# A change to a kernel

A Trainium2 kernel in raw Bass. Each change is traced through the code before it is run; then its result is given, and at the end why.

## The inputs

From the reference program:

~~~python
kernel_name = 'mk_adaln_attn_ffn_d2_seqx_r8_6e4ce1'
~~~

The reference program's inputs, by name, type and shape:

~~~text
x: float32 [8, 256, 128]
cond_1024: float32 [8, 128]
L0_cond_WQ_w: float32 [128, 1024]
L0_cond_WQ_b: float32 [1024]
L0_cond_WK_w: float32 [128, 1024]
L0_cond_WK_b: float32 [1024]
L0_cond_WV_w: float32 [128, 1024]
L0_cond_WV_b: float32 [1024]
L0_cond_WO_w: float32 [1024, 128]
L0_cond_WO_b: float32 [128]
L0_attn_Wqkv: float32 [128, 3072]
L0_attn_Wout: float32 [1024, 128]
L0_attn_bout: float32 [128]
L0_cond2_W_ir: float32 [128, 128]
L0_cond2_W_iz: float32 [128, 128]
L0_cond2_W_in: float32 [128, 128]
L0_cond2_b_ir: float32 [128]
L0_cond2_b_iz: float32 [128]
L0_cond2_b_in: float32 [128]
L0_cond2_W_hr: float32 [128, 128]
L0_cond2_W_hz: float32 [128, 128]
L0_cond2_W_hn: float32 [128, 128]
L0_cond2_b_hn: float32 [128]
L0_ffn_router_w: float32 [8, 128]
L0_ffn_W1: float32 [8, 128, 512]
L0_ffn_b1: float32 [8, 512]
L0_ffn_W2: float32 [8, 512, 128]
L0_ffn_b2: float32 [8, 128]
L1_cond_W: float32 [128, 256]
L1_cond_b: float32 [128]
L1_cond_alpha: float32 [128]
L1_attn_w_q12: float32 [128, 256]
L1_attn_w_k12: float32 [128, 256]
L1_attn_w_v: float32 [128, 128]
L1_attn_lambda_q1: float32 [128]
L1_attn_lambda_k1: float32 [128]
L1_attn_lambda_q2: float32 [128]
L1_attn_lambda_k2: float32 [128]
L1_cond2_weight: float32 [128, 128]
L1_ffn_gate_w: float32 [8, 128]
L1_ffn_wg: float32 [8, 512, 128]
L1_ffn_wu: float32 [8, 512, 128]
L1_ffn_wd: float32 [8, 128, 512]
~~~

## The kernel

This version passes the check below. Parts that the changes do not touch are left out, as marked.

~~~python
from contextlib import ExitStack
import concourse.bass as bass
from concourse import mybir
F32 = mybir.dt.float32
BF16 = mybir.dt.bfloat16
I32 = mybir.dt.int32
ACT = mybir.ActivationFunctionType
ALU = mybir.AluOpType
AX = mybir.AxisListType
P = 128
B, T, D = 8, 256, 128
TOK = B * T
NBLK = TOK // P
HEADS, HD = 16, 64
INNER = HEADS * HD
NC = INNER // P
# ... lines 17 to 33 left out
    def sb(name, shape, dt=F32):
        return ctx.enter_context(nc.sbuf_tensor(name, shape, dt))
    n.sb = sb
# ... lines 37 to 63 left out
def setup(nc, n, a, wq, wk, wv, wo):
# ... lines 65 to 68 left out
    with ExitStack() as local:
# ... lines 70 to 77 left out
        with nc.Block() as block:
# ... lines 79 to 117 left out
            def _(pe):
                pe.wait_ge(ident_done, 1)
                for _ in range(3):
                    nc.tensor.matmul(turn[1][:, :, :], n.ident[:, :], n.ident[:, :].unsqueeze(1).broadcast_to([P, 4, P]),
# ... lines 122 to 131 left out
def local_attention(nc, n, a, yB, wq, wk, wv, wo, wqkv, wout):
    J = 3
    GB = 2
    W = GB * T
    NG = B // GB
    STEPS = NG * NC
    LAG = NC + 2
    NK = LAG + 2
    R = 32
    HR = HEADS
    SCALE = float(HD) ** -0.5
    with ExitStack() as local:
        def sb(name, shape, dt=F32):
            return local.enter_context(nc.sbuf_tensor(name, shape, dt))
        def ps(name, shape, dt=F32):
            return local.enter_context(nc.psum_tensor(name, shape, dt))
# ... lines 148 to 151 left out
        pick = sb("pick", [2 * 3 * HR, J, NC, 2, HD], BF16)
# ... lines 153 to 160 left out
        qb = [sb(f"qb{i}", [P, W]) for i in range(3)]
        kb = sb("kb", [P, NK, GB, T + 2])
        prod = [sb(f"prod{i}", [P, J, W]) for i in range(2)]
        sc_sb = sb("sc_sb", [P, W])
# ... lines 165 to 169 left out
        probT = sb("probT", [2 * 3 * HR, 2, W], BF16)
        p0T = sb("p0T", [HEADS, W])
        term = [sb(f"term{i}", [P, J, W]) for i in range(2)]
        pair = [sb(f"pair{i}", [P, W]) for i in range(2)]
        pj = [ps(f"pj{i}", [P, W]) for i in range(2)]
        bc = [ps(f"bc{i}", [P, W]) for i in range(2)]
        sc = ps("sc", [P, W])
        y_ps = ps("y_ps", [P, W])
        tok = ps("tok", [P, W])
        tr = ps("tr", [2 * 3 * HR, 2, W], BF16)
# ... lines 180 to 191 left out
        with nc.Block() as block:
            @block.sync
            def _(sp):
                sp.dma_start(wqkv[:, :], a["L0_attn_Wqkv"]).then_inc(n.load_linear, 16)
                sp.dma_start(wout[:, :, :], a["L0_attn_Wout"].rearrange("(c p) d -> p c d", p=P)).then_inc(n.load_linear, 16)
                for i, key in enumerate(("L0_cond2_W_ir", "L0_cond2_W_iz", "L0_cond2_W_in",
                                         "L0_cond2_W_hr", "L0_cond2_W_hz", "L0_cond2_W_hn")):
                    sp.dma_start(n.gru_w[:, i, :], a[key]).then_inc(n.load_later, 16)
                for i, key in enumerate(("L0_cond2_b_hn", "L0_cond2_b_ir", "L0_cond2_b_iz", "L0_cond2_b_in")):
# ... lines 201 to 207 left out
            def _(pool):
                pool.memset(pick[:, :, :, :, :], 0.0).then_inc(const_a, 1)
                done = 1
                for j in range(J):
                    for part in range(3):
                        pool.wait_ge(const_a, done)
                        pool.affine_select(out=pick[:, j, :, :, :], in_=pick[:, j, :, :, :], compare_op=ALU.not_equal,
                                           fill=1.0, base=-HR * part - 3 * HR * (j % 2), pattern=[[-2, NC], [-1, 2], [0, HD]],
# ... lines 216 to 218 left out
            def _(pe):
                nc.tensor.matmul(y_ps[:, :], n.ident[:, :], n.ident[:, :].unsqueeze(1).broadcast_to([P, 4, P]), start=True, stop=True)
                pe.wait_ge(n.load_local, 64)
                for i, w in enumerate((wk, wv)):
# ... lines 223 to 226 left out
                def project(s, i):
                    if s >= STEPS:
                        return
                    g, c = divmod(s, NC)
                    k = 2 * s + i
                    if k >= 2:
                        pe.wait_ge(proj_kept, k - 1)
                    w = (wq, wk)[i]
                    nc.tensor.matmul(pj[k % 2][:, :], w[:, P * c:P * c + P], n.xB[:, W * g:W * g + W],
                                     start=True, stop=True).then_inc(proj_done, 1)
                def turn_wq(half):
                    for i in range(4):
                        c = 4 * half + i
                        mm = nc.tensor.transpose(bc[half][:, P * i:P * i + P], wq[:, P * c:P * c + P], n.ident[:, :])
# ... lines 241 to 254 left out
                def turn_cond_values(half):
                    if half == 0:
                        pe.wait_ge(wav_kept, 1)
                        pe.wait_ge(wq_kept, 2)
                    for i in range(4):
                        b = 4 * half + i
                        mm = nc.tensor.transpose(bc[half][0:HEADS, P * i:P * i + P], wavT[:, b, :], n.ident[:, :])
# ... lines 262 to 268 left out
                def scores(s, j):
                    if s >= STEPS:
                        return
                    g, c = divmod(s, NC)
# ... lines 273 to 310 left out
                def spread_probs(u, j):
                    if not 0 <= u < STEPS:
                        return
                    g, c = divmod(u, NC)
# ... lines 315 to 325 left out
                def project_out(u):
                    if not 0 <= u < STEPS:
                        return
                    g, c = divmod(u, NC)
# ... lines 330 to 344 left out
                project(0, 0)
                project(0, 1)
                turn_wq(0)
                project(1, 0)
                turn_wq(1)
                project(1, 1)
                pe.wait_ge(cond_split, 2)
                pe.wait_ge(const_done, 2)
                for s in range(STEPS + LAG + 1):
                    u = s - LAG
                    project(s + 2, 0)
                    if s % NC == 2 and 1 <= s // NC <= NG:
                        project(s + 2, 1)
# ... lines 358 to 361 left out
                    else:
                        spread_probs(u, 0)
                        project(s + 2, 1)
# ... lines 365 to 376 left out
                    if s % NC == 0 and 1 <= s // NC <= NG:
# ... lines 378 to 384 left out
            def _(act):
# ... lines 386 to 401 left out
                def keep_wq(half):
                    act.wait_ge(wq_turned, half + 1)
                    nc.scalar.activation(wqT[:, 4 * half:4 * half + 4, :].rearrange("p c d -> p (c d)"), bc[half][:, :],
                                         ACT.Copy).then_inc(wq_kept, 1)
                def keep_cond_values(half):
                    act.wait_ge(av_turned, half + 1)
                    nc.scalar.activation(av_wo[:, 4 * half:4 * half + 4, :].rearrange("p b d -> p (b d)"),
                                         bc[half][0:HEADS, :], ACT.Copy).then_inc(av_kept, 1)
# ... lines 410 to 430 left out
                def keep_y(g):
                    act.wait_ge(y_part, NC * (g + 1))
                    nc.scalar.activation(yB[:, W * g:W * g + W], y_ps[:, :], ACT.Identity,
# ... lines 434 to 438 left out
                for s in range(STEPS + LAG + 1):
                    after, at = divmod(s, NC)
                    if at == 0 and 1 <= after <= NG:
                        keep_scores(after - 1)
                    if at == 2 and 1 <= after <= NG:
# ... lines 444 to 449 left out
                    if at == 0 and 1 <= after <= NG:
# ... lines 451 to 454 left out
            def _(dve):
# ... lines 456 to 466 left out
                for h in range(2):
                    last = nc.vector.memset(headsel[HD * h:HD * h + HD, R + h:R + h + 1], 1.0)
                last.then_inc(const_done, 1)
                dve.wait_ge(cond_proj, 2)
                for i, (dst, b0) in enumerate(((akT, bk0), (avT, bv0))):
                    src = pj[i][:, 0:NC * B].rearrange("p (c b) -> p c b", b=B)
                    bias = n.cols[:, b0:b0 + NC].unsqueeze(2).broadcast_to([P, NC, B])
                    nc.vector.tensor_tensor(dst[:, :, :], src, bias, ALU.add).then_inc(cond_kept, 1)
                dve.wait_ge(cond_kept, 2)
                for dst, src, scale in ((akZ, akT, SCALE), (avZ, avT, 1.0)):
                    for h in range(2):
                        at = slice(HD * h, HD * h + HD)
                        last = nc.vector.tensor_scalar(dst[at, :, :, h], src[at, :, :], scale, None, ALU.mult)
                    last.then_inc(cond_split, 1)
                def product(s):
# ... lines 482 to 488 left out
                    q = qb[s % 3][:, :].rearrange("p (b t) -> p b t", b=GB).unsqueeze(1).broadcast_to([P, J, GB, T])
# ... lines 490 to 495 left out
                def keep_cond_keys():
                    dve.wait_ge(gq_done, 1)
                    for dst, src in ((gq[:, :, :], tok[:, 0:P]), (grow[:, :, :], tok[0:1, P:2 * P])):
                        last = nc.vector.tensor_copy(dst[:, :, 0:HR].rearrange("p b (c h) -> p b c h", h=2),
                                                     src.rearrange("p (c b h) -> p b c h", b=B, h=2))
                    last.then_inc(gq_kept, 1)
# ... lines 502 to 509 left out
                def soft_shift(g):
                    dve.wait_ge(soft, 9 * g + 1)
                    flat = tok[:, :].rearrange("p (i j e) -> p i j e", j=J + 1, e=R)[:, :, :, 0:HR]
                    nc.vector.tensor_tensor(s_sh[:, :, :, :], flat, s_max[:, :, :].unsqueeze(2).broadcast_to(wide),
# ... lines 514 to 518 left out
                def soft_reciprocal(g):
                    dve.wait_ge(soft, 9 * g + 3)
                    nc.vector.reciprocal(s_rec[:, :, :], s_sum[:, :, :]).then_inc(soft, 1)
                def soft_scale(g):
# ... lines 523 to 526 left out
                    nc.vector.tensor_tensor(prob[:, :, :, :], s_exp[:, :, 1:J + 1, :],
                                            s_rec[:, :, :].unsqueeze(2).broadcast_to([P, 4, J, HR]), ALU.mult).then_inc(soft, 1)
# ... lines 529 to 561 left out
                for s in range(STEPS + LAG + 1):
                    u = s - LAG
                    after, at = divmod(s, NC)
                    g = after - 1 if 1 <= after <= NG else None
# ... lines 566 to 580 left out
                        part_high(g)
                    if s == 1:
                        keep_cond_products()
                    if s == 2:
                        keep_cond_keys()
                    if s == 3:
                        keep_cond_bias()
                    if g is not None and at == 0:
                        soft_max(g)
                    weighted(u, 2)
                    if split:
                        part_rest(g)
                        part_middle(g)
                    if g is not None and at == 0:
                        soft_shift(g)
                    pair_terms(u)
                    if split:
                        part_last(g)
                        part_low(g)
def linear_attention(nc, n, yB, wqkv, wout):
    SEG = T // P
    EPS = 1e-6
    PIECES = 12
    ELU = 8
    W = P + 2
    GROUPS = ((0, 1, 2), (3, 4, 5), (6, 7))
    NG = len(GROUPS)
    with ExitStack() as local:
        def sb(name, shape, dt=F32):
            return local.enter_context(nc.sbuf_tensor(name, shape, dt))
        def ps(name, shape):
            return local.enter_context(nc.psum_tensor(name, shape, F32))
        def sem(name):
            return local.enter_context(nc.semaphore(name))
        kk = [sb(f"kk{i}", [P, SEG, INNER]) for i in range(2)]
        vv = [sb(f"vv{i}", [P, SEG, NC, 2, HD + 1]) for i in range(2)]
# ... lines 617 to 630 stand in the diff
        elu_done = sem("l_elu"); v_kept = sem("l_v"); kv_done = sem("l_kv"); kv_kept = sem("l_kv_kept")
        att_done = sem("l_att"); rec_step = sem("l_rec"); normed = sem("l_normed")
        turned = sem("l_turned"); turned_kept = sem("l_turned_kept"); out_done = sem("l_out"); added = sem("l_added")
        def kind(i):
            if i >= ELU:
                return "v", i - ELU
            return ("k", "q")[i // 2 % 2], 2 * (i // 4) + i % 2
        def elu_target(b, i):
            what, j = kind(i)
            if what == "k":
                return kk[b % 2][:, j // 2, 512 * (j % 2):512 * (j % 2) + 512]
            return qq[b % 2][:, 2 * j:2 * j + 2, :].rearrange("p c t -> p (c t)")
        bias_high = sb("bias_high", [2 * SPLIT + E, 4, P], BF16)
        bias_rest = sb("bias_rest", [2 * SPLIT + E, 4, P])
        bias_split = sem("bias_split")
        with nc.Block() as block:
            @block.gpsimd
            def _(pool):
                pool.wait_ge(n.load_later, n.later_loads)
                done = 0
                for width, count, at in ((1, 4, 0), (E, 1, 4)):
                    for part in range(3):
                        rows = slice(SPLIT * part, SPLIT * part + width)
                        value = n.gru_b[rows, :, :] if at == 0 else n.b2[rows, :].unsqueeze(1)
                        high, rest = bias_high[rows, 0:count, :], bias_rest[rows, 0:count, :]
                        for _ in range(part):
                            pool.tensor_copy(high, value).then_inc(bias_split, 1)
                            done += 1
                            pool.wait_ge(bias_split, done)
                            pool.tensor_tensor(rest, value, high, ALU.subtract).then_inc(bias_split, 1)
                            done += 1
                            pool.wait_ge(bias_split, done)
                            value = rest
                        pool.tensor_copy(n.bias_parts[rows, at:at + count, :], value).then_inc(bias_split, 1)
                        done += 1
            @block.tensor
            def _(pe):
                pe.wait_ge(n.load_linear, 32)
                def project(b, i):
                    if b >= B:
                        return
                    g = PIECES * b + i
                    if g >= 2:
                        pe.wait_ge(piece_kept, g - 1)
                    what, j = kind(i)
                    if what == "q":
                        for c in range(2):
                            c0 = (2 * j + c) * P
                            mm = nc.tensor.matmul(pj[g % 2][:, T * c:T * c + T], wqkv[:, c0:c0 + P],
                                                  yB[:, T * b:T * b + T], start=True, stop=True)
                    else:
                        at = T * b + P * (j // 2)
                        c0 = INNER * (1 if what == "k" else 2) + 512 * (j % 2)
                        mm = nc.tensor.matmul(pj[g % 2][:, :], yB[:, at:at + P], wqkv[:, c0:c0 + 512],
                                              start=True, stop=True)
                    mm.then_inc(proj_done, 1)
                def key_values(b, j):
                    g = 2 * b + j
                    if g >= 2:
                        pe.wait_ge(kv_kept, g - 1)
                    for k in range(NC // 2):
                        c = NC // 2 * j + k
                        for i in range(SEG):
                            for h in range(2):
                                at = P * c + HD * h
                                mm = nc.tensor.matmul(kv_ps[j][HD * h:HD * h + HD, k, :], kk[b % 2][:, i, at:at + HD],
# ... lines 697 to 714 stand in the diff
                        c = 4 * half + k
                        mm = nc.tensor.transpose(t_ps[:, k, :], heads[:, i, P * c:P * c + P], n.ident[:, :])
                    mm.then_inc(turned, 1)
                def outputs(b):
                    pe.wait_ge(turned_kept, 4 * (b + 1))
                    if b >= 1:
                        pe.wait_ge(added, b)
                    for c in range(NC):
                        mm = nc.tensor.matmul(out_ps[:, :], wout[:, c, :], headsT[:, c, :], start=(c == 0), stop=(c == NC - 1))
                    mm.then_inc(out_done, 1)
                pe.wait_ge(const, 1)
                for i in range(PIECES):
                    project(0, i)
                for b in range(B):
                    pe.wait_ge(elu_done, ELU * (b + 1))
                    pe.wait_ge(v_kept, 4 * (b + 1))
                    for i in range(2):
# ... lines 732 to 752 stand in the diff
            def _(act):
                act.wait_ge(const, 1)
                def keep(b, i):
                    if b >= B:
                        return
                    g = PIECES * b + i
                    act.wait_ge(proj_done, g + 1)
                    if i >= ELU:
                        j = i - ELU
                        if b >= 2:
                            act.wait_ge(kv_done, 2 * (b - 1))
                        out = vv[b % 2][:, j // 2, 4 * (j % 2):4 * (j % 2) + 4, :, 0:HD]
                        nc.scalar.activation(out, pj[g % 2][:, :].rearrange("p (c h f) -> p c h f", h=2, f=HD), ACT.Copy).then_inc(piece_kept, 1)
                        act.wait_ge(piece_kept, g + 1)
                        act.sem_inc(v_kept, 1)
                        return
                    e = ELU * b + i
                    if e >= 2:
                        act.wait_ge(elu_done, e - 1)
                    nc.scalar.activation(ex[e % 2][:, :], pj[g % 2][:, :], ACT.Exp).then_inc(elu_in, 1)
                    nc.scalar.activation(rl[e % 2][:, :], pj[g % 2][:, :], ACT.Relu).then_inc(elu_in, 1)
                    act.wait_ge(elu_in, 2 * (e + 1))
                    act.sem_inc(piece_kept, 1)
                def keep_turned(b, j):
                    i, half = divmod(j, 2)
                    act.wait_ge(turned, 4 * b + j + 1)
                    if b >= 1 and j == 0:
                        act.wait_ge(out_done, b)
                    nc.scalar.activation(headsT[:, 4 * half:4 * half + 4, P * i:P * i + P], t_ps[:, :, :],
                                         ACT.Copy).then_inc(turned_kept, 1)
                for i in range(PIECES):
                    keep(0, i)
                for b in range(B):
                    for i in range(6):
                        keep(b + 1, i)
                    keep_turned(b, 0)
                    keep(b + 1, 6)
                    keep_turned(b, 1)
                    keep(b + 1, 7)
                    keep(b + 1, 8)
                    keep_turned(b, 2)
                    keep(b + 1, 9)
                    keep_turned(b, 3)
                    keep(b + 1, 10)
                    keep(b + 1, 11)
            @block.vector
# ... lines 799 to 805 stand in the diff
                        return
                    g = ELU * b + e
                    dve.wait_ge(elu_in, 2 * (g + 1))
# ... lines 809 to 841 stand in the diff
                    x = n.xT[:, :].rearrange("p (t b) -> p b t", b=B)[:, b]
                    nc.vector.scalar_tensor_tensor(x, out_ps[:, :], n.cols[:, bout:bout + 1], n.xB[:, T * b:T * b + T],
                                                   ALU.add, ALU.add).then_inc(added, 1)
                for e in range(ELU):
                    elu(0, e)
                for b in range(B):
                    keep_key_values(b, 0)
# ... lines 849 to 857 stand in the diff
    GROUPS = T // G
    JOBS = GROUPS * E
    HALVES = 2 * JOBS
    STEPS = HALVES + 4
    FREE = G - 1
    SEG = T // P
    FILL = 5
    BURST = 23
    IN_SCAN = (GROUPS - 1) * (G - 1)
    EARLY, MIDDLE, LATE = 2, 4, 2
    b10, b20, r0 = ROWS["b1"][0], ROWS["b2_0"][0], ROWS["router"][0]
    assert IN_SCAN % 2 == 1
    def expert_step(s):
        return (s // G - 1) * (G - 1) + s % G if s >= G and s % G != FREE else None
    with ExitStack() as local:
        def sb(name, shape, dt=F32):
            return local.enter_context(nc.sbuf_tensor(name, shape, dt))
        def sem(name):
            return local.enter_context(nc.semaphore(name))
        def bank(name, stack=local):
            return stack.enter_context(nc.psum_tensor(name, [P, 512], F32))
        h_bank, y_bank, turn = [bank("gh_ps0")], [bank("gy_ps0")], bank("g_turn")
        slot = [turn[:, P * i:P * i + P] for i in range(4)]
        hid = [sb(f"ghid{i}", [P, NF, P]) for i in range(2)]
        diff, y0 = sb("g_diff", [P, D]), sb("g_y0", [P, D])
        top, mark, first_e, choice = sb("g_top", [P, 1]), sb("g_mark", [P, E]), sb("g_first", [P, 1]), sb("g_choice", [P, P])
        choiceT = sb("g_choiceT", [P, P], BF16)
        iota_m8, zero_hot = sb("g_iota", [P, E]), sb("g_zero_hot", [P, E])
        logits = sb("logits", [P, NBLK, E])
        picks, parts = sb("r_picks", [P, NBLK, P], BF16), sb("r_parts", [P, NBLK, P], BF16)
        h_in = sem("g_h_in"); h_done = sem("g_h_done"); y_in = sem("g_y_in"); summed = sem("g_summed")
        logits_in = sem("g_logits"); choosing = sem("g_choosing"); choice_in = sem("g_choice_in")
        choice_kept = sem("g_choice_kept"); bias_in = sem("g_bias_in"); bias_kept = sem("g_bias_kept"); back_in = sem("g_back_in"); kept = sem("g_kept")
        def second(ap):
            return ap.rearrange("p (b two) -> p two b", two=2)[:, 1]
        def first(ap):
            return ap.rearrange("p (b two) -> p two b", two=2)[:, 0]
# ... lines 895 to 898 left out
        def expert_products(pe, w):
            rings = len(h_bank)
            if w < HALVES:
                v, half = divmod(w, 2)
                grp, e = divmod(v, E)
                if w >= rings:
                    pe.wait_ge(h_done, 2 * (w - rings + 1))
                for f in range(2):
                    c0 = P * (2 * half + f)
                    mm = nc.tensor.matmul(h_bank[w % rings][:, P * f:P * f + P], w1[:, e, c0:c0 + P], tokens(grp), start=True, stop=True)
                mm.then_inc(h_in, 1)
            if 1 <= w <= HALVES:
                v, half = divmod(w - 1, 2)
                e = v % E
                pe.wait_ge(h_done, 2 * w)
                if half == 0 and v >= rings:
                    pe.wait_ge(summed, v - rings + 1)
                for f in (2 * half, 2 * half + 1):
                    mm = nc.tensor.matmul(y_bank[v % rings][:, 0:P], hid[v % 2][:, f, :], w2[:, e, f, :], start=(f == 0), stop=(f == NF - 1))
                if half:
                    mm.then_inc(y_in, 1)
            grp, k = divmod(w, G)
            if k == 0 and grp < GROUPS:
                if grp:
                    pe.wait_ge(bias_kept, grp)
                nc.tensor.matmul(slot[2][:, 0:E], tokens(grp), n.cols[:, r0:r0 + E], start=True, stop=True).then_inc(logits_in, 1)
            if k == 2 and grp < GROUPS:
                pe.wait_ge(choosing, 4 * (grp + 1))
                nc.tensor.transpose(slot[2], choice[:, :], n.ident[:, :]).then_inc(choice_in, 1)
            if k == 2 and grp:
                pe.wait_ge(bias_kept, grp)
                pe.wait_ge(summed, E * grp)
                nc.tensor.transpose(slot[1], diff[:, :], n.ident[:, :])
                nc.tensor.transpose(slot[0], y0[:, :], n.ident[:, :]).then_inc(back_in, 1)
            if k == 5 and grp < GROUPS:
                pe.wait_ge(choice_kept, grp + 1)
                pe.wait_ge(kept, 2 * grp)
                nc.tensor.matmul(slot[2], n.bias_parts[:, 4, :], choiceT[:, :], start=True, stop=True).then_inc(bias_in, 1)
        def expert_relu(act, w):
            if w >= HALVES:
                return
            v, half = divmod(w, 2)
# ... lines 941 to 944 left out
            for f in range(2):
                at = b10 + NF * e + 2 * half + f
                nc.scalar.activation(hid[v % 2][:, 2 * half + f, :], h_bank[w % len(h_bank)][:, P * f:P * f + P], ACT.Relu,
                                     bias=n.cols[:, at:at + 1]).then_inc(h_done, 1)
        def choose(dve, g, k):
# ... lines 950 to 959 left out
            else:
# ... lines 961 to 964 left out
                ins = V.scalar_tensor_tensor(choice[:, 0:3 * SPLIT].rearrange("p (k c) -> p k c", c=SPLIT)[:, :, 0:E],
                                             iota_m8[:, :].unsqueeze(1).broadcast_to(three), first_e[:, 0:1],
                                             zero_hot[:, :].unsqueeze(1).broadcast_to(three), ALU.is_equal, ALU.subtract)
            ins.then_inc(choosing, 1)
        def expert_sums(dve, w):
            V = nc.vector
            grp, k = divmod(w, G)
            if k == 3 and grp:
                cols = slice(P * (grp - 1), P * grp)
                dve.wait_ge(back_in, grp)
                V.scalar_tensor_tensor(n.xT[:, cols], slot[0], n.cols[:, b20:b20 + 1], n.xT[:, cols],
                                       ALU.add, ALU.add).then_inc(kept, 1)
                dve.wait_ge(bias_kept, grp)
                V.tensor_tensor(diffT[:, cols], slot[1], diffT[:, cols], ALU.add).then_inc(kept, 1)
            if k == 4 and grp < GROUPS:
                dve.wait_ge(choice_in, grp + 1)
                V.tensor_copy(choiceT[:, :], slot[2]).then_inc(choice_kept, 1)
            if k == 5 and grp < GROUPS:
                dve.wait_ge(bias_in, grp + 1)
                V.tensor_copy(diffT[:, P * grp:P * grp + P], slot[2]).then_inc(bias_kept, 1)
            v = w // 2 - 1
            if w % 2 == 0 and 0 <= v < JOBS:
                g, e = divmod(v, E)
# ... lines 988 to 998 left out
            if k == 0 and grp < GROUPS:
                choose(dve, grp, 0)
            if k == 1 and grp < GROUPS:
                for i in range(1, 4):
                    choose(dve, grp, i)
        with ExitStack() as scan:
# ... lines 1005 to 1016 left out
            const = ssem("g_const"); r_pre = ssem("r_pre"); z_pre = ssem("z_pre"); n_pre = ssem("n_pre")
# ... lines 1018 to 1023 left out
            with nc.Block() as block:
# ... lines 1025 to 1029 left out
                def _(pool):
# ... lines 1031 to 1033 left out
                    for g in range(GROUPS):
# ... lines 1035 to 1037 left out
                def _(pe):
                    pe.wait_ge(n.load_later, n.later_loads)
                    four = n.identb[:, :].unsqueeze(1).broadcast_to([P, 4, P])
                    for _ in range(BURST):
                        nc.tensor.matmul(y_bank[0][:, :], n.identb[:, :], four, start=True, stop=True)
                    pe.wait_ge(const, 4)
# ... lines 1044 to 1059 left out
                    def block_logits(m):
                        b, half = divmod(m, SEG)
                        pe.wait_ge(turned_b, GROUPS // SEG * (half + 1))
                        return nc.tensor.matmul(slot[3][:, E * m:E * m + E], hB[:, b, P * half:P * half + P],
                                                n.cols[:, r0:r0 + E], start=True, stop=True)
                    inputs(0, -1)
                    for s in range(T):
# ... lines 1067 to 1076 left out
                        if s % G == FREE:
                            if s // G + 1 < GROUPS:
# ... lines 1079 to 1082 left out
                        else:
# ... lines 1084 to 1087 left out
                            grp, k = divmod(w, G)
                            if GROUPS // SEG + 2 <= grp < GROUPS // SEG + 2 + B // 2 and k in (8, 12):
                                pe.wait_ge(bias_kept, grp + 1)
                                block_logits(SEG * (2 * (grp - GROUPS // SEG - 2) + (k == 12)))
# ... lines 1092 to 1096 left out
                def _(act):
                    act.preload_act_table(ACT.Sigmoid)
                    act.wait_ge(const, 4)
# ... lines 1100 to 1110 left out
                def _(dve):
                    V = nc.vector
                    for i in range(2):
                        V.memset(reset[i][:, :], 0.0)
                        V.memset(fresh[i][:, :], 0.0)
                        last = V.memset(mix[i][:, :], 0.0)
                    V.memset(choice[:, :], 0.0)
                    last.then_inc(const, 1)
                    V.tensor_scalar(iota_m8[:, :], n.iota8[:, :], -float(E), None, ALU.add).then_inc(const, 1)
                    V.tensor_scalar(zero_hot[:, :], n.iota8[:, :], 0.0, None, ALU.is_equal).then_inc(const, 1)
                    V.memset(hist[:, 0:16 * (G + 8)], 0.0).then_inc(const, 1)
                    dve.wait_ge(const, 4)
# ... lines 1123 to 1150 left out
        before = sb("before", [P, P])
# ... lines 1152 to 1160 left out
        const = sem("r_const"); step = sem("r_step")
# ... lines 1162 to 1167 left out
        with ExitStack() as early:
            tp = early.enter_context(nc.psum_tensor("tp", [P, TOK], BF16))
            tq = early.enter_context(nc.psum_tensor("tq", [P, TOK], BF16))
            with nc.Block() as block:
                @block.gpsimd
                def _(pool):
                    pool.memset(before[:, :], 1.0).then_inc(const, 1)
                    pool.wait_ge(const, 1)
                    pool.affine_select(out=before[:, :], in_=before[:, :], compare_op=ALU.is_gt, fill=0.0,
                                       base=0, pattern=[[-1, P]], channel_multiplier=1).then_inc(const, 1)
# ... lines 1178 to 1205 left out
                def _(dve):
# ... lines 1207 to 1211 left out
                    def per_token(ap):
                        return ap[:, :].unsqueeze(2).broadcast_to(wide)
# ... lines 1214 to 1217 left out
                    ramp = iota_m8[:, :].unsqueeze(1).broadcast_to(wide)
# ... lines 1219 to 1221 left out
                    done(V.tensor_copy(pick_parts, chosen[:, :, :].unsqueeze(2).broadcast_to([P, NBLK, 3, E])))
                    dve.wait_ge(exp_done, 1)
                    done(V.tensor_reduce(total[:, :], prob[:, :, :], AX.X, ALU.add))
                    done(V.reciprocal(best[:, :], total[:, :]))
# ... lines 1226 to 1239 left out
        pieces = [(i, c0, min(PIECE, TOK - c0), k) for i in range(NBLK) for k, c0 in enumerate(range(P * i, TOK, PIECE))]
        NP = len(pieces)
        w1st = w0 + EARLY + MIDDLE + LATE
        with ExitStack() as middle:
# ... lines 1244 to 1246 left out
            with nc.Block() as block:
                @block.tensor
                def _(pe):
# ... lines 1250 to 1277 left out
                    four = n.identb[:, :].unsqueeze(1).broadcast_to([P, 4, P])
# ... lines 1279 to 1305 left out
                def _(dve):
# ... lines 1307 to 1337 left out
                    for m in range(4):
                        blocks = slice(4 * m, 4 * m + 4)
                        V.tensor_tensor(diag[:, blocks, :], n.identb[:, :].unsqueeze(1).broadcast_to([P, 4, P]),
                                        keep[:, blocks].unsqueeze(2).broadcast_to([P, 4, P]), ALU.mult).then_inc(diag_done, 1)
# ... lines 1342 to 1346 left out
        with nc.Block() as block:
            @block.tensor
            def _(pe):
# ... lines 1350 to 1353 left out
                four = n.identb[:, :].unsqueeze(1).broadcast_to([P, 4, P])
# ... lines 1355 to 1363 left out
            def _(dve):
                V = nc.vector
                for m in range(4):
                    pair = slice(2 * m, 2 * m + 2)
# ... lines 1368 to 1375 left out
def gate_scan(nc, n, a, s2, qk, vt, xt, wb, wgT, wuT, wdT):
    G = 32
# ... lines 1378 to 1391 left out
        at = G * (g - 1) + INPUTS_AT
# ... lines 1393 to 1396 left out
    plan, at = {}, 0
    def put(earliest, items):
        nonlocal at
        at = max(at, earliest)
# ... lines 1401 to 1415 left out
    with ExitStack() as local:
        def sb(name, shape, dt=F32):
            return local.enter_context(nc.sbuf_tensor(name, shape, dt))
# ... lines 1419 to 1438 left out
        turned = sem("s_turned"); w_kept = sem("w_kept"); const = sem("s_const"); z_in = sem("z_in")
# ... lines 1440 to 1445 left out
        with nc.Block() as block:
            @block.sync
            def _(sp):
                sp.sem_clear(n.early_sems)
                for j, (key, dst, e) in enumerate(jobs):
# ... lines 1451 to 1475 left out
            def _(pe):
# ... lines 1477 to 1485 left out
                four = n.identb[:, :].unsqueeze(1).broadcast_to([P, 4, P])
# ... lines 1487 to 1489 left out
                pe.wait_ge(const, 2)
# ... lines 1491 to 1543 left out
            def _(act):
# ... lines 1545 to 1547 left out
                act.wait_ge(const, 2)
                for s in range(T):
# ... lines 1550 to 1554 left out
                    j, k = divmod(s - 5, EVERY)
# ... lines 1556 to 1580 left out
            def _(dve):
# ... lines 1582 to 1584 left out
                nc.vector.tensor_scalar(leak[:, :], n.cols[:, al:al + 1], -1.0, 1.0, ALU.mult, ALU.add).then_inc(const, 1)
                nc.vector.memset(ones_w[:, :], 1.0)
                nc.vector.memset(s2[:, 0:B], 0.0).then_inc(const, 1)
                dve.wait_ge(const, 2)
# ... lines 1589 to 1599 left out
def diff_attention(nc, n, s2, qk, vt, xt, wb, mt, mrow):
    SPAN = 32
    SCALE = float(D) ** -0.25
    EPS, LAMBDA_INIT = 1e-5, 0.8
    SEG = T // P
# ... lines 1605 to 1608 left out
    with ExitStack() as local:
        def sb(name, shape, dt=F32):
            return local.enter_context(nc.sbuf_tensor(name, shape, dt))
        def ps(name):
            return local.enter_context(nc.psum_tensor(name, [P, 512], F32))
# ... lines 1614 to 1617 left out
        sums = sb("d_sums", [P, UNITS, 2])
# ... lines 1619 to 1627 left out
        s_ps = [ps(f"s_ps{i}").rearrange("p (m t) -> p m t", m=2) for i in range(2)]
        t_ps = [ps(f"dt_ps{i}")[:, 0:SEG * P].rearrange("p (s t) -> p s t", s=SEG) for i in range(2)]
        o_ps = [ps(f"o_ps{i}")[:, 0:D] for i in range(2)]
        x_ps, m_ps = ps("dx_ps"), ps("dm_ps")
# ... lines 1632 to 1635 left out
        least_done = sem("d_least"); mean_done = sem("d_mean_done"); unit_done = sem("d_unit"); normed = sem("d_normed")
# ... lines 1637 to 1642 left out
        turns = {key: i for i, (key, _) in enumerate(sorted(turns.items(), key=lambda kv: kv[1]))}
        with nc.Block() as block:
            @block.gpsimd
            def _(pool):
                pool.memset(power[:, :], -0.5)
                for u in range(UNITS):
                    one = slice(u, u + 1)
                    pool.wait_ge(exp_done, 2 * u + 1)
                    pool.tensor_scalar(least[:, one], sums[:, u, 0:1], D * EPS / GAIN ** 2, None, ALU.mult).then_inc(least_done, 1)
# ... lines 1652 to 1659 left out
            def _(pe):
# ... lines 1661 to 1667 left out
                for i, row in enumerate(("lk1", "lk2")):
# ... lines 1669 to 1681 left out
                def scores(u):
                    b, i = divmod(u, SEG)
# ... lines 1684 to 1696 left out
                def attend(u):
                    pe.wait_ge(t_kept, u + 1)
                    if u >= 2:
                        pe.wait_ge(normed, u - 1)
                    else:
                        pe.wait_ge(lam_exp, 1)
                    if u % 4 == 0:
                        pe.wait_ge(x_kept, turns["v", u // 4] + 1)
                    for i in range(SEG):
                        mm = nc.tensor.matmul(o_ps[u % 2], diffT[u % 2][:, i, :], vt[:, u // SEG * SEG + i, :],
                                              start=(i == 0), stop=(i == SEG - 1))
                    mm.then_inc(o_in, 1)
                def turn_x(b):
                    pe.wait_ge(normed, 2 * b + 2)
# ... lines 1711 to 1725 left out
                for u in range(LAST + 1):
# ... lines 1727 to 1730 left out
                    if 1 <= u <= UNITS:
                        attend(u - 1)
# ... lines 1733 to 1739 left out
            def _(act):
                act.preload_act_table(ACT.Exp)
                for g, src in ((0, x_ps), (1, m_ps)):
                    act.wait_ge(qk_in, g + 1)
                    out = qk[:, 2 * g:2 * g + 2, :].rearrange("p k (b t) -> p k t b", b=B)[:, :, T - SPAN:T]
                    for i in range(2):
                        last = nc.scalar.activation(out[:, i], src[:, 256 * i:256 * i + 256].rearrange("p (t b) -> p t b", b=B),
                                                    ACT.Copy, scale=1.0 if g else -SCALE)
                    last.then_inc(qk_kept, 1)
# ... lines 1749 to 1778 left out
            def _(dve):
                V = nc.vector
                for i, row in enumerate(("lq1", "lq2")):
                    r0 = ROWS[row][0]
                    last = V.tensor_copy(lq[:, i, :], n.cols[:, r0:r0 + 1].broadcast_to([P, P]))
                last.then_inc(pre, 1)
# ... lines 1785 to 1794 left out
                def difference(u):
                    p = u % 2
                    dve.wait_ge(exp_done, 2 * (u + 1))
                    V.reciprocal(inv1[p][:, :], sums[:, u, 1:2]).then_inc(inv_done, 1)
# ... lines 1799 to 1808 left out
                def norm(u):
                    dve.wait_ge(unit_done, u + 1)
                    V.scalar_tensor_tensor(xt[:, u, :], o_ps[u % 2], unit[:, u:u + 1], xt[:, u, :],
                                           ALU.mult, ALU.add).then_inc(normed, 1)
# ... lines 1813 to 1845 left out
def sparse_experts(nc, n, xt, mt, mrow, yrow, wgT, wuT, wdT, out):
# ... lines 1847 to 1855 left out
    with ExitStack() as local:
        def sb(name, shape, dt=F32):
            return local.enter_context(nc.sbuf_tensor(name, shape, dt))
        def ps(name, shape, dt=F32):
            return local.enter_context(nc.psum_tensor(name, shape, dt))
# ... lines 1861 to 1863 left out
        val, mark, one, two, both = (sb(k, wide) for k in ("m_val", "m_mark", "m_one", "m_two", "m_both"))
# ... lines 1865 to 1889 left out
        gu = [ps(f"gu{i}", [P, FF]) for i in range(4)]
        t_ps = [ps(f"xt_ps{i}", [P, NF, P]) for i in range(2)]
        bank_a, bank_b = ps("bank_a", [P, 4, P]), ps("bank_b", [P, 4, P])
# ... lines 1893 to 1897 left out
        const = sem("x_const"); step = sem("x_step"); gap_in = sem("x_gap"); exp_done = sem("x_exp")
# ... lines 1899 to 1905 left out
        with nc.Block() as block:
            @block.tensor
            def _(pe):
                pe.wait_ge(const, 2)
# ... lines 1910 to 1926 left out
                def hidden(j):
# ... lines 1928 to 1934 left out
                    for k, wT in enumerate((wgT, wuT)):
# ... lines 1936 to 1967 left out
            def _(act):
# ... lines 1969 to 1971 left out
                act.wait_ge(const, 2)
# ... lines 1973 to 2004 left out
            def _(dve):
# ... lines 2006 to 2012 left out
                def per_token(ap):
                    return ap.unsqueeze(2).broadcast_to(wide)
                done(V.tensor_scalar(iota_m8[:, :], n.iota8[:, :], -float(E), None, ALU.add))
                scores = mt[:, :, D:D + E]
                ramp = iota_m8[:, :].unsqueeze(1).broadcast_to(wide)
# ... lines 2018 to 2035 left out
                dve.wait_ge(const, 2)
# ... lines 2037 to 2044 left out
                done(V.tensor_tensor(over[:, :, :], size[:, :].unsqueeze(2).broadcast_to(by_e),
                                     steps_of[:, :].unsqueeze(1).broadcast_to(by_e), ALU.is_gt))
# ... lines 2047 to 2055 left out
                done(V.tensor_tensor(base[:, :, :], base[:, :, :], shift[:, :].unsqueeze(2).broadcast_to(by_e), ALU.add))
                after()
                done(V.tensor_tensor(place[:, :, :], cum_ps, base[:, :, :], ALU.add))
                for k, hot in enumerate((one, two)):
# ... lines 2060 to 2073 left out
                V.tensor_tensor(in_blk[:, :, :], blk_ramp[:, :].unsqueeze(1).broadcast_to(every),
                                hi_f[:, :].unsqueeze(2).broadcast_to(every), ALU.is_equal).then_inc(blk_done, 1)
                dve.wait_ge(blk_done, 1)
                V.tensor_tensor(load[:, :, 1, :], in_blk[:, :, :], pair_no[:, :].unsqueeze(2).broadcast_to(every),
                                ALU.mult).then_inc(pay_done, 1)
                for c in range(4):
                    eight = [P, 8, P]
                    V.tensor_tensor(in_lane[:, 8 * c:8 * c + 8, :], lane[:, :].unsqueeze(1).broadcast_to(eight),
                                    lo_f[:, 8 * c:8 * c + 8].unsqueeze(2).broadcast_to(eight), ALU.is_equal).then_inc(lane_done, 1)
                cover = [1, COLS, E]
                done(V.tensor_tensor(passed[:, :, :], blk_ramp[0:1, :].unsqueeze(2).broadcast_to(cover),
                                     edge[0:1, :].unsqueeze(1).broadcast_to(cover), ALU.is_ge))
# ... lines 2086 to 2106 left out
                done(V.reciprocal(p_top[:, :], p_sum[:, :]))
# ... lines 2108 to 2126 left out
                for g in range(4):
                    dve.wait_ge(y_back[g], 32)
                    for k, (y, p) in enumerate(((y0, p_top), (y1, p_next))):
# ... lines 2130 to 2135 left out
            def _(pool):
                pool.memset(tri[:, :], 1.0).then_inc(const, 1)
                pool.wait_ge(const, 1)
# ... lines 2139 to 2148 left out
                pool.iota(dump[:, :], pattern=[[P, COLS]], base=K * TOK, channel_multiplier=1, **ok).then_inc(const, 1)
# ... lines 2150 to 2227 left out
~~~

## The check

Each version is built for the chip and then run in the instruction-level simulator with its race detector on. The run must end, and the outputs must be finite and agree with the reference within bounds. A version can fail by a data race, a semaphore race, a deadlock, NaN or inf, wrong values, a read of memory that it has not written, or a refusal by the build. The simulator fills memory that was never written with NaN and refuses most reads of bytes that still belong to an earlier tile.

## Change 1, to the kernel above

~~~diff
--- before.py
+++ after.py
@@ -617,14 +617,14 @@
         qq = [sb(f"qq{i}", [P, NC, T]) for i in range(2)]
         ex = [sb(f"ex{i}", [P, 512]) for i in range(2)]
         rl = [sb(f"rl{i}", [P, 512]) for i in range(2)]
-        kv = sb("kv", [P, NC, W])
-        den = [sb(f"den{i}", [P, 3, 2]) for i in range(2)]
-        rec = [sb(f"rec{i}", [P, 3, 2]) for i in range(2)]
+        kv = sb("kv", [P, NC, HD + 1])
+        den = [sb(f"den{i}", [P, 2, NC // 2]) for i in range(2)]
+        rec = [sb(f"rec{i}", [P, 2, NC // 2]) for i in range(2)]
         heads = sb("l_heads", [P, SEG, INNER])
         headsT = sb("l_headsT", [P, NC, T])
         pj = [ps(f"lpj{i}", [P, 512]) for i in range(2)]
         kv_ps = [ps(f"kv_ps{i}", [P, NC // 2, HD + 1]) for i in range(2)]
-        att_ps = [ps(f"att_ps{i}", [P, 3, W]) for i in range(2)]
+        att_ps = [ps(f"att_ps{h}", [P, NC // 2, HD + 1]) for h in range(2)]
         t_ps = ps("lt_ps", [P, 4, P])
         out_ps = ps("out_ps", [P, T])
         const = sem("l_const"); proj_done = sem("l_proj"); piece_kept = sem("l_kept"); elu_in = sem("l_elu_in")
@@ -697,18 +697,21 @@
                                                       vv[b % 2][:, i, c, h, :], start=(i == 0), stop=(i == SEG - 1))
                     mm.then_inc(kv_done, 1)
                 def attend(b, j):
-                    i, grp = divmod(j, NG)
-                    g = 2 * NG * b + j
-                    pe.wait_ge(kv_kept, 2 * b + (1, 2, 2)[grp])
-                    if g >= 2:
-                        pe.wait_ge(normed, g - 1)
-                    for k, c in enumerate(GROUPS[grp]):
-                        mm = nc.tensor.matmul(att_ps[g % 2][:, k, :], qq[b % 2][:, c, P * i:P * i + P], kv[:, c, :],
-                                              start=True, stop=True)
+                    i, half = divmod(j, 2)
+                    g = 4 * b + j
+                    pe.wait_ge(kv_kept, 2 * b + half + 1)
+                    if g >= 1:
+                        pe.wait_ge(normed, g)
+                    for k in range(NC // 2):
+                        c = NC // 2 * half + k
+                        for h in range(2):
+                            at = slice(HD * h, HD * h + HD)
+                            mm = nc.tensor.matmul(att_ps[h][:, k, :], qq[b % 2][at, c, P * i:P * i + P], kv[at, c, :],
+                                                  start=True, stop=True)
                     mm.then_inc(att_done, 1)
                 def turn(b, j):
                     i, half = divmod(j, 2)
-                    pe.wait_ge(normed, 2 * NG * b + NG * i + (2, 3)[half])
+                    pe.wait_ge(normed, 4 * b + j + 1)
                     if 4 * b + j >= 1:
                         pe.wait_ge(turned_kept, 4 * b + j)
                     for k in range(4):
@@ -732,21 +735,22 @@
                         key_values(b, i)
                     for i in range(NG):
                         project(b + 1, i)
-                    for i in range(NG):
-                        attend(b, i)
-                        project(b + 1, NG + i)
-                    attend(b, 3)
+                    attend(b, 0)
+                    project(b + 1, 3)
+                    project(b + 1, 4)
+                    attend(b, 1)
                     turn(b, 0)
+                    project(b + 1, 5)
                     project(b + 1, 6)
-                    attend(b, 4)
+                    attend(b, 2)
                     turn(b, 1)
                     project(b + 1, 7)
-                    attend(b, 5)
                     project(b + 1, 8)
+                    attend(b, 3)
                     turn(b, 2)
                     project(b + 1, 9)
+                    project(b + 1, 10)
                     turn(b, 3)
-                    project(b + 1, 10)
                     project(b + 1, 11)
                     outputs(b)
             @block.scalar
@@ -799,7 +803,7 @@
             def _(dve):
                 for i in range(2):
                     nc.vector.memset(vv[i][:, :, :, :, HD:HD + 1], 1.0)
-                nc.vector.memset(kv[:, :, :], 0.0).then_inc(const, 1)
+                nc.vector.memset(den[0][:, :, :], 1.0).then_inc(const, 1)
                 dve.wait_ge(const, 1)
                 def elu(b, e):
                     if b >= B:
@@ -809,33 +813,31 @@
                     if b >= 2 and e == 0:
                         dve.wait_ge(kv_done, 2 * (b - 1))
                     if b >= 2 and e == 2:
-                        dve.wait_ge(att_done, 2 * NG * (b - 1))
+                        dve.wait_ge(att_done, 4 * (b - 1))
                     nc.vector.scalar_tensor_tensor(elu_target(b, e), ex[g % 2][:, :], 1.0, rl[g % 2][:, :],
                                                    ALU.min, ALU.add).then_inc(elu_done, 1)
                 def keep_key_values(b, j):
                     dve.wait_ge(kv_done, 2 * b + j + 1)
                     if b >= 1 and j == 0:
-                        dve.wait_ge(att_done, 2 * NG * b)
+                        dve.wait_ge(att_done, 4 * b)
                     chunks = slice(NC // 2 * j, NC // 2 * (j + 1))
-                    for h in range(2):
-                        at = slice(HD * h, HD * h + HD)
-                        nc.vector.tensor_copy(kv[at, chunks, HD * h:HD * h + HD], kv_ps[j][at, :, 0:HD])
-                        last = nc.vector.tensor_copy(kv[at, chunks, P + h:P + h + 1], kv_ps[j][at, :, HD:HD + 1])
-                    last.then_inc(kv_kept, 1)
+                    nc.vector.tensor_copy(kv[:, chunks, :], kv_ps[j][:, :, :]).then_inc(kv_kept, 1)
                 def normalise(b, j):
-                    i, grp = divmod(j, NG)
-                    g, k, c = 2 * NG * b + j, len(GROUPS[grp]), GROUPS[grp][0]
+                    i, half = divmod(j, 2)
+                    g = 4 * b + j
                     dve.wait_ge(att_done, g + 1)
                     if b >= 1 and j == 0:
                         dve.wait_ge(turned, 4 * b)
-                    nc.vector.tensor_scalar(den[g % 2][:, 0:k, :], att_ps[g % 2][:, 0:k, P:W], EPS, None, ALU.add).then_inc(rec_step, 1)
-                    dve.wait_ge(rec_step, 2 * g + 1)
-                    nc.vector.reciprocal(rec[g % 2][:, 0:k, :], den[g % 2][:, 0:k, :]).then_inc(rec_step, 1)
-                    dve.wait_ge(rec_step, 2 * g + 2)
-                    out = heads[:, i, P * c:P * (c + k)].rearrange("p (c h d) -> p c h d", h=2, d=HD)
-                    nc.vector.tensor_tensor(out, att_ps[g % 2][:, 0:k, 0:P].rearrange("p c (h d) -> p c h d", h=2),
-                                            rec[g % 2][:, 0:k, :].unsqueeze(3).broadcast_to([P, k, 2, HD]),
-                                            ALU.mult).then_inc(normed, 1)
+                    for h in range(2):
+                        nc.vector.tensor_scalar(den[g % 2][:, h, :], att_ps[h][:, :, HD], EPS, None, ALU.add).then_inc(rec_step, 1)
+                    dve.wait_ge(rec_step, 3 * g + 2)
+                    nc.vector.reciprocal(rec[g % 2][:, :, :], den[g % 2][:, :, :]).then_inc(rec_step, 1)
+                    dve.wait_ge(rec_step, 3 * g + 3)
+                    out = heads[:, i, 4 * P * half:4 * P * half + 4 * P].rearrange("p (c h d) -> p h c d", h=2, d=HD)
+                    for h in range(2):
+                        last = nc.vector.tensor_tensor(out[:, h], att_ps[h][:, :, 0:HD],
+                                                       rec[g % 2][:, h, :].unsqueeze(2).broadcast_to([P, NC // 2, HD]), ALU.mult)
+                    last.then_inc(normed, 1)
                 def add(b):
                     dve.wait_ge(out_done, b + 1)
                     bout = ROWS["bout"][0]
@@ -849,9 +851,16 @@
                     keep_key_values(b, 1)
                     elu(b + 1, 0)
                     elu(b + 1, 1)
-                    for e in range(2, ELU):
-                        elu(b + 1, e)
-                        normalise(b, e - 2)
+                    elu(b + 1, 2)
+                    normalise(b, 0)
+                    elu(b + 1, 3)
+                    elu(b + 1, 4)
+                    normalise(b, 1)
+                    elu(b + 1, 5)
+                    elu(b + 1, 6)
+                    normalise(b, 2)
+                    elu(b + 1, 7)
+                    normalise(b, 3)
                     add(b)
 def recurrence(nc, n, a, hist, w1, w2, diffT):
     G = P // B
~~~

### Trace

1. The hunks, in order.
 - Allocation: `kv` becomes [P, 8, 65]. `den` and `rec` become [P, 2, 4]. `att_ps` stays two tensors, now [P, 4, 65] and indexed by head h instead of by job parity.
 - `attend`/`turn`: four jobs per batch (i, half) instead of six, with K=64 matmuls, one per head. Semaphores: `kv_kept`, `normed`, `att_done`.
 - PE order: the attend/project/turn sequence is rearranged.
 - Constants: the memset of `kv` becomes one of `den[0]`, on `const`.
 - DVE: `att_done` targets use 4 per batch, `keep_key_values` is one copy, and `normalise` has three `rec_step` increments and two products.
 - DVE order: eight elu calls interleaved with four normalise calls.

2. PSUM space. pj 2, kv_ps 2, att_ps 2, t_ps 1 and out_ps 1 make eight tensors, as before. `att_ps` holds 4·65·4 = 1040 bytes, below 2048 and the same shape as the untouched `kv_ps`. Is each tensor inside one bank? If tensors were packed tightly, the k=3 slice of `kv_ps1` would run over bytes 5916 to 6176, across the boundary at 6144. The kernel that passes has that tensor, so tensors start on banks. SBUF use shrinks.

3. Operands of attend. `qq[b % 2][at, c, P*i:P*i+P]` is [64, 128] and `kv[at, c, :]` is [64, 65], both starting at partition 0 or 64; the output is [128, 65]. K=64 on both sides. The Trainium skill's TensorE page takes the row tile from the operands' start partition, at 0/32/64/96, so both starts are legal. N=65 fp32 fits a bank.

4. Can two row tiles write one bank at once? The PSUM page says that different row tiles in one bank × quadrant collide. Here h=0 always goes to `att_ps[0]` and h=1 always to `att_ps[1]`, which are separate banks. Within one bank every attend matmul uses the same row tile. The full-height matmuls around them write pj, t_ps or out_ps. No collision.

5. Accumulation bits. Each attend matmul has `start=True, stop=True`, so it overwrites its own 65 columns. Clearing the bank's bits leaves the data of k=0..2 intact, and nothing accumulates there later.

6. Does `att_done` on the last matmul cover both banks? It is attached to h=1, k=3. The TensorE page states that matmuls complete in program order, concurrent tiles included, so it covers all eight.

7. Is the removed zeroing of `kv` needed? The old code multiplied full 128-row block-diagonal operands. The new read is `kv[at, c, 0:65]`. `tensor_copy(kv[:, chunks, :], kv_ps[j][:, :, :])` writes all 128 partitions and 65 columns of chunks 4j..4j+3. `kv_ps[j]` is written by `kv_ps[j][HD*h:HD*h+HD, k, :]` for both h and k 0..3. Every byte read is written, column 64 being the key sum from the ones column of `vv`.

8. `const`. The last DVE memset carries the single increment, and PE and ACT wait for 1. The `vv` memsets precede it on DVE, whose queue is strict FIFO. The dummy memset writes `den[0]`; `dve.wait_ge(const, 1)` precedes the later tensor_scalar, which overwrites both h rows. The 1.0 never survives into a result.

9. `kv_kept` counts. One increment per call, so call (b, j) reaches 2b+j+1. Attend waits `2*b + half + 1`: b=0 half=0 needs 1, half=1 needs 2; b=7 half=1 needs 16, the final total. For reuse of `kv`, `keep_key_values(b, 0)` waits att_done 4b, meaning every attend of b-1 is done. At b=1 that is 4; at b=7 it is 28.

10. Reuse of `qq`. elu(b, 2) is the first q piece, since kind(2) gives ("q", 0). It waits att_done 4(b-1), which covers attends of batches 0..b-2. The same buffer was last read by batch b-2. At b=2 the wait is 4, correct.

11. Reuse of `att_ps`. Attend g overwrites both banks, waiting normed g. `normed` rises once per normalise, on the second product, after the first product, both denominator reads and the reciprocal. g=1 waits 1, g=31 waits 31. No PE write meets a DVE read in these banks.

12. `rec_step`. Per job there are two tensor_scalar increments and one reciprocal. g=0: waits 2, then 3. g=1: from 3, waits 5, then 6. g=31: waits 95, then 96. Increments and waits all sit on DVE, and none of the next job's increments is issued before the waits pass. Could reciprocal g overwrite `rec[g%2]` while product g-2 reads it? `att_done` g+1 follows a PE wait on normed g, which covers product g-2.

13. Shapes in normalise. `att_ps[h][:, :, HD]` is [P, 4] with step 65. A trailing integer index already appears in `dst[at, :, :, h]`. `den[..][:, h, :]` is [P, 4]. `out` is [P, 2, 4, 64] from 512 columns; `out[:, h]`, `att_ps[h][:, :, 0:HD]` and the broadcast rec are all [P, 4, 64]. Each DVE instruction takes one PSUM tensor at most. Column index 512·half + 128c + 64h + d is the head layout that turn reads with c = 4·half + k.

14. `heads` and turn. turn(b, j) waits normed 4b+j+1, the job with the same (i, half). normalise(b, 0) waits turned 4b, and PE issued those turns in batch b-1. Later jobs follow it on DVE.

15. Deadlock, middle batch, with pieces p, keeps k, elus e. Projection i needs keep i-2; keep i<8 needs elu i-2.
 - p2 runs after k0. attend0 needs only the earlier batch's normed. p3 needs k1; p4 needs k2, which needs e0.
 - attend1 needs norm0, which follows e2, and k2 has p2. turn0 the same.
 - p5 needs k3 (e1); p6 needs k4 (p4, e2). attend2 needs norm1 after e3, e4, whose k3, k4 are available.
 - turn1 needs the kept turn 0, behind k5 on ACT. k5 needs p5, already issued, and e3.
 - p7 needs k5; p8 needs k6, which needs p6 and e4. attend3 needs norm2 after e5, e6: available.
 - turn2 needs kept turn 1, after k6. p9 needs k7 (p7, e5). p10 needs k8, directly after k7, with p8 issued.
 - turn3 needs norm3 after e7 (k7) and kept turn 2, after k8. p11 needs k9, after kept turn 2. outputs needs kept turn 3, after k9.
 - k10 and k11 then have p10 and p11. No cycle.

16. Ends. Batch 0 starts with all 12 pieces and 8 elus, as before. In batch 7 project, keep and elu return at once; attend, normalise, turn, keep_turned alternate: attend1 on norm0, turn1 on kept turn 0, and so on. All finish. Moving p10 before turn3 leaves the order of pieces on PE unchanged, so `proj_done` and `piece_kept` keep their meaning.

17. Weighing. The arithmetic equals the old block-diagonal product without the zero terms, and EPS enters the same way. The riskiest new access is the single-buffered overwrite of `att_ps[h]` by two row tiles. It is closed by `pe.wait_ge(normed, g)` and by giving each head its own bank. No fault was found, so the forecast is a pass.

Verdict before the run: it passes the check (chance of passing: 92 in 100).

### Result

The version passed the check.

## Why change 1 passed

A near version failed with a data race:

~~~text
PsumBankConflict: PSUM bank conflict (core 0): PE WRITE(att_ps0) and the earlier PE WRITE(att_ps0) both use PSUM bank 4, partitions 0-31, and nothing orders them: the earlier instruction is PE instruction #538 and engine PE is only synchronized with PE instructions through #534. PSUM collision: two Tensor Engine matmuls from different row tiles (stationary operands at SBUF partitions 0 and 64, tiling mode 64x128) write the same PSUM bank quadrant (partitions 0-127 and 0-127) without ordering. The PE array runs different row tiles of one tiling mode concurrently; on trn2 this is NRT error 1004 (PSUM_COLLISION) at 4 or more fp32 columns per matmul and silently wrong sums at 1-2 columns.
[cut]
~~~

From that version to this one (the hunks that bear on the fault; 5 others are left out):

~~~diff
--- before.py
+++ after.py
@@ -619,11 +619,11 @@
         rl = [sb(f"rl{i}", [P, 512]) for i in range(2)]
         kv = sb("kv", [P, NC, HD + 1])
-        den = [sb(f"den{i}", [P, 3, 2]) for i in range(2)]
-        rec = [sb(f"rec{i}", [P, 3, 2]) for i in range(2)]
+        den = [sb(f"den{i}", [P, 2, NC // 2]) for i in range(2)]
+        rec = [sb(f"rec{i}", [P, 2, NC // 2]) for i in range(2)]
         heads = sb("l_heads", [P, SEG, INNER])
         headsT = sb("l_headsT", [P, NC, T])
         pj = [ps(f"lpj{i}", [P, 512]) for i in range(2)]
         kv_ps = [ps(f"kv_ps{i}", [P, NC // 2, HD + 1]) for i in range(2)]
-        att_ps = [ps(f"att_ps{i}", [P, 3, 2, HD + 1]) for i in range(2)]
+        att_ps = [ps(f"att_ps{h}", [P, NC // 2, HD + 1]) for h in range(2)]
         t_ps = ps("lt_ps", [P, 4, P])
         out_ps = ps("out_ps", [P, T])
@@ -698,18 +698,19 @@
                     mm.then_inc(kv_done, 1)
                 def attend(b, j):
-                    i, grp = divmod(j, NG)
-                    g = 2 * NG * b + j
-                    pe.wait_ge(kv_kept, 2 * b + (1, 2, 2)[grp])
-                    if g >= 2:
-                        pe.wait_ge(normed, g - 1)
-                    for k, c in enumerate(GROUPS[grp]):
+                    i, half = divmod(j, 2)
+                    g = 4 * b + j
+                    pe.wait_ge(kv_kept, 2 * b + half + 1)
+                    if g >= 1:
+                        pe.wait_ge(normed, g)
+                    for k in range(NC // 2):
+                        c = NC // 2 * half + k
                         for h in range(2):
                             at = slice(HD * h, HD * h + HD)
-                            mm = nc.tensor.matmul(att_ps[g % 2][:, k, h, :], qq[b % 2][at, c, P * i:P * i + P], kv[at, c, :],
+                            mm = nc.tensor.matmul(att_ps[h][:, k, :], qq[b % 2][at, c, P * i:P * i + P], kv[at, c, :],
                                                   start=True, stop=True)
                     mm.then_inc(att_done, 1)
                 def turn(b, j):
                     i, half = divmod(j, 2)
-                    pe.wait_ge(normed, 2 * NG * b + NG * i + (2, 3)[half])
+                    pe.wait_ge(normed, 4 * b + j + 1)
                     if 4 * b + j >= 1:
                         pe.wait_ge(turned_kept, 4 * b + j)
~~~

The easiest place to break was the split of each K=128 product into two K=64 matmuls. Their operands `qq[b % 2][at, c, ...]` and `kv[at, c, :]` start at partition 0 for one head and 64 for the other, so they are different row tiles that the array may run together. The PSUM skill page and the message give the rule: two row tiles of one tiling mode must not write one bank quadrant unordered.

This version keeps it with `att_ps[h][:, k, :]`. Head 0 always writes one tensor and head 1 the other, and each lies in its own bank. Within a bank, all attend matmuls use one row tile.

The near version wrote `att_ps[g % 2][:, k, h, :]`, so both heads of a job shared a bank. Its message names `att_ps0`, bank 4, stationary operands at partitions 0 and 64, tiling mode 64x128. The pair is likely an h=0 and an h=1 matmul of one job, between which no wait stands.

Indexing by head removes the double buffer by job. `pe.wait_ge(normed, g)` replaces it: PE writes job g only after the second product of job g-1, the last DVE read of both banks. The zeroed off-diagonal blocks of `kv` are no longer read, because each head contracts only its own 64 partitions.

The trace in hindsight. The forecast was right. Step 4 decided it: it names the row-tile collision and closes it by the bank per head; step 11 closes the single buffering. Two sentences fall short without changing the outcome. Step 15 says that attend0 needs only the earlier batch's `normed`, but it also waits for `kv_kept` at 2b+1, which `keep_key_values(b, 0)` supplies before the elus of the next batch. Step 4's list of full-height matmuls omits those of `key_values`, which write `kv_ps`, in banks that no attend matmul writes. Recounted: `normed` waits 1 to 31, `rec_step` waits 95 and 96 at g=31, `kv_kept` 16 at the end, and 5916 to 6176 for the packed slice all hold.

Step 2 inferred that tensors start on banks from the passing kernel. The message fits this: `att_ps0` in bank 4, after two pj and two kv_ps tensors. The pass settles the deadlock walk of step 15 and the operand legality of steps 3 and 13 for the simulator and build; a chip run is not run.

To carry over. When a full-height matmul is split into matmuls whose operands start at different partitions, check that row tiles of one tiling mode do not write one PSUM bank quadrant unordered, for example by giving each its own bank, then recheck the wait that frees that bank if the indexing gave up a double buffer.
